# A change to a kernel

A Trainium2 kernel in Tile. Each change is traced through the code before it is run; then its result is given, and at the end why.

## The inputs

From the reference program:

~~~python
kernel_name = 'mk_adaln_attn_ffn_d2_seqx_r4_903e4a'
~~~

The reference program's inputs, by name, type and shape:

~~~text
x: float32 [8, 512, 256]
cond_1024: float32 [8, 256]
L0_cond_weight: float32 [1, 256, 256, 1]
L0_attn_adj_rows: int32 [32768]
L0_attn_adj_cols: int32 [32768]
L0_attn_adj_vals: float32 [32768]
L0_attn_wq: float32 [256, 64]
L0_attn_wk: float32 [256, 64]
L0_attn_wv_w: float32 [256, 256]
L0_attn_wv_b: float32 [256]
L0_attn_qkv_w: float32 [256, 1536]
L0_attn_out_w: float32 [512, 256]
L0_attn_out_b: float32 [256]
L0_attn_conv_w: float32 [8, 1, 33, 1]
L0_cond2_Wx: float32 [256, 1024]
L0_cond2_Wh: float32 [256, 1024]
L0_cond2_b: float32 [1024]
L0_ffn_Wq: float32 [256, 1024]
L0_ffn_bq: float32 [1024]
L0_ffn_Wk: float32 [256, 1024]
L0_ffn_bk: float32 [1024]
L0_ffn_Wv: float32 [256, 1024]
L0_ffn_bv: float32 [1024]
L0_ffn_Wr: float32 [256, 16]
L0_ffn_br: float32 [16]
L0_ffn_Wo: float32 [256, 256]
L0_ffn_bo: float32 [256]
L1_cond_base_up: float32 [256, 256]
L1_cond_base_down: float32 [256, 256]
L1_cond_ln_gamma: float32 [256]
L1_cond_ln_beta: float32 [256]
L1_cond_W1: float32 [256, 256]
L1_cond_bias1: float32 [256]
L1_cond_W2: float32 [256, 8192]
L1_cond_bias2: float32 [8192]
L1_attn_norm_weight: float32 [256]
L1_attn_w_qkv: float32 [3072, 256]
L1_attn_w_out: float32 [256, 1024]
L1_attn_persist_mem: float32 [16, 4, 64]
L1_cond2_Wx: float32 [256, 256]
L1_cond2_Wh: float32 [256, 256]
L1_cond2_b: float32 [256]
L1_ffn_gate_w: float32 [256, 16]
L1_ffn_gate_b: float32 [16]
L1_ffn_shared_wg: float32 [256, 128]
L1_ffn_shared_wu: float32 [256, 128]
L1_ffn_shared_wd: float32 [128, 256]
L1_ffn_experts_wg: float32 [16, 256, 128]
L1_ffn_experts_wu: float32 [16, 256, 128]
L1_ffn_experts_wd: float32 [16, 128, 256]
~~~

## The kernel

This version passes the check below. Parts that the changes do not touch are left out, as marked.

~~~python
from contextlib import ExitStack
import numpy as np
import concourse.bass as bass
import concourse.tile as tile
from concourse import mybir
from concourse.masks import make_causal_mask, make_identity
F32 = mybir.dt.float32
I32 = mybir.dt.int32
U32 = mybir.dt.uint32
AF = mybir.ActivationFunctionType
ALU = mybir.AluOpType
AX = mybir.AxisListType
PSUM = bass.MemoryType.PSUM
DRAM = bass.MemoryType.DRAM
P = 128
B = 8
S = 512
D = 256
E = 32768
NEG = -1.0e30
GT = 16
TB = 128
class State:
    def __init__(self, tc, inp, es):
        self.tc, self.nc, self.inp = tc, tc.nc, inp
        nc = self.nc
        c = es.enter_context(tc.tile_pool(name="const", bufs=1))
        self.ident = c.tile([P, P], F32, name="ident")
        make_identity(nc, self.ident)
        self.ones = c.tile([P, P], F32, name="ones")
        nc.vector.memset(self.ones, 1.0)
        self.cols = c.tile([P, 10], F32, name="cols")
        nc.sync.dma_start(out=self.cols, in_=inp["cols"])
        self.cond = c.tile([B, D], F32, name="cond")
        nc.sync.dma_start(out=self.cond, in_=inp["cond"])
        self.condT = c.tile([P, 2, B], F32, name="condT")
        condp = c.tile([B, D], F32, name="condp")
        nc.sync.dma_start(out=condp, in_=inp["cond_p"])
        self.h0T = c.tile([P, 2, B], F32, name="h0T")
        self.xT = c.tile([P, 2, B, S], F32, name="xT")
        with tc.tile_pool(name="c_ps", bufs=1, space=PSUM) as ps:
            pt = ps.tile([P, 2, B], F32, name="pt")
            for k in range(2):
                nc.tensor.transpose(pt[:, k, :], self.cond[:, k * P : (k + 1) * P], self.ident[:B, :B])
            nc.vector.tensor_copy(self.condT, pt)
            ph = ps.tile([P, 2, B], F32, name="ph")
            for k in range(2):
                nc.tensor.transpose(ph[:, k, :], condp[:, k * P : (k + 1) * P], self.ident[:B, :B])
            nc.vector.tensor_copy(self.h0T, ph)
    def pool(self, es, name, bufs=1, space=None):
        if space is None:
            return es.enter_context(self.tc.tile_pool(name=name, bufs=bufs))
        return es.enter_context(self.tc.tile_pool(name=name, bufs=bufs, space=space))
def bcast_rows(ap, parts, dims, offset=0):
    return bass.AP(ap.tensor, ap.offset + offset, [[0, parts]] + [list(d) for d in dims])
def load_kp(nc, pool, src, name, n, k=2, eng=None):
# ... lines 57 to 59 left out
def nystrom(K, dr, denseT, xgT):
    nc, inp = K.nc, K.inp
    ident, ones = K.ident, K.ones
    mm = nc.tensor.matmul
    H, PR, M = 8, 4, 64
    with ExitStack() as es:
        npool = K.pool(es, "n")
        big = K.pool(es, "n_big", 7)
        sp = K.pool(es, "n_s", 2)
# ... lines 69 to 106 left out
        for pr in range(PR):
# ... lines 108 to 116 left out
        for pr in range(PR):
# ... lines 118 to 144 left out
        rs = npool.tile([P, 1], F32, name="rs")
# ... lines 146 to 153 left out
        X = npool.tile([P, PR, M], F32, name="X")
        nc.vector.tensor_copy(X, a2[:, :, 0, :])
        pX = pairs(X, eyes, "pX")
        XT = npool.tile([P, PR, M], F32, name="XT")
        nc.scalar.copy(XT, pX)
        Z = zp.tile([P, PR, M], F32, name="Z", tag="Z")
        ZT = zp.tile([P, PR, M], F32, name="ZT", tag="ZT")
        nc.vector.tensor_scalar(Z, XT, rs, None, ALU.mult)
        nc.vector.tensor_scalar(ZT, X, rs, None, ALU.mult)
        for it in range(6):
            py = pairs(XT, Z, "py")
            pyt = pairs(Z, XT, "pyt")
            T = zp.tile([P, PR, M], F32, name="T", tag="T")
            YT = zp.tile([P, PR, M], F32, name="YT", tag="YT")
# ... lines 168 to 171 left out
                T = zp.tile([P, PR, M], F32, name="T", tag="T")
# ... lines 173 to 175 left out
            Z = zp.tile([P, PR, M], F32, name="Z", tag="Z")
            ZT = zp.tile([P, PR, M], F32, name="ZT", tag="ZT")
# ... lines 178 to 181 left out
        for pr in range(PR):
# ... lines 183 to 194 left out
        for pr in range(PR):
# ... lines 196 to 237 left out
        pw = pairs(ZT, kv, "pw")
# ... lines 239 to 241 left out
        for pr in range(PR):
            po = pp.tile([P, S], F32, name="po", tag="po")
# ... lines 244 to 253 left out
            pg = ps.tile([P, S], F32, name="pg", tag="mm")
# ... lines 255 to 259 left out
    ident, xT = K.ident, K.xT
    mm = nc.tensor.matmul
    with ExitStack() as es:
        tp = K.pool(es, "a_wt")
        ep = K.pool(es, "a_e", 8)
        sp = K.pool(es, "a_w", 3)
# ... lines 266 to 298 left out
                pd = ps.tile([P, 2, D], F32, name="pd", tag="mm")
# ... lines 300 to 306 left out
                pt = ps.tile([P, 2, 2, P], F32, name="pt", tag="mm")
# ... lines 308 to 312 left out
def edge_sums(K, enc0, ps, pq, dr, alpha):
    nc, inp = K.nc, K.inp
    mm = nc.tensor.matmul
    NE = E // P
    with ExitStack() as es:
        xp = K.pool(es, "x")
        sp = K.pool(es, "x_s", 3)
        rows = xp.tile([P, NE], I32, name="rows")
# ... lines 321 to 326 left out
        half = xp.tile([P, NE], I32, name="half")
# ... lines 328 to 333 left out
        iota = xp.tile([P, 32], F32, name="iota")
        nc.gpsimd.iota(iota, [[1, 32]], base=0, channel_multiplier=0, allow_small_or_imprecise_dtypes=True)
        rf = xp.tile([P, NE], F32, name="rf")
# ... lines 337 to 349 left out
        for dst, w, sc in ((q0, wq, 1.0 / 8.0), (k0, wk, 1.0)):
# ... lines 351 to 372 left out
        GR = 16
# ... lines 374 to 391 left out
        pr = ps.tile([P, S], F32, name="pr", tag="mm")
# ... lines 393 to 395 left out
        nc.vector.tensor_reduce(nmA, pr, AX.X, ALU.max, negate=True)
        nc.scalar.activation(alpha, pr, AF.Exp, bias=nmA, accum_out=smA)
# ... lines 398 to 401 left out
    xT = K.xT
    mm = nc.tensor.matmul
# ... lines 404 to 443 left out
        hT, lw = states()
# ... lines 445 to 460 left out
    for _ in range(5):
# ... lines 462 to 465 left out
    wx = load_kp(nc, wp, inp["lstm_wx"], "wx", 1024)
# ... lines 467 to 479 left out
    ident, xT = K.ident, K.xT
    mm = nc.tensor.matmul
    STT = nc.vector.scalar_tensor_tensor
    XB = GT
    RB = 8
    with ExitStack() as es:
        wp = K.pool(es, "l_w")
        sp = K.pool(es, "l_s", 3)
        rp = K.pool(es, "l_r", 2)
        xp = K.pool(es, "l_xw", 2)
        psx = K.pool(es, "l_px", 1, PSUM)
        psg = K.pool(es, "l_pg", 1, PSUM)
        wx, wh, bias = weights
        h0 = wp.tile([P, 2, B], F32, name="h0")
        nc.vector.tensor_scalar(h0, K.h0T, 2.0, None, ALU.mult)
        pick = ident.rearrange("p (b t) -> p t b", b=B)
# ... lines 496 to 499 left out
        X = sp.tile([P, 4, 2, B], F32, name="X", tag="X")
        nc.vector.memset(X[:, 3], 0.0)
        def project(t0):
            xw = xp.tile([P, 1024], F32, name="xw", tag="xw")
            px = psx.tile([P, 1024], F32, name="px", tag="px")
            xc = xp.tile([P, 2, P], F32, name="xc", tag="xc")
# ... lines 506 to 522 left out
        proj = project(0)
        xw = next(proj)
        for _ in proj:
            pass
        proj = iter(())
        nxt = None
        ring = None
        seed(0, xw)
        E = mybir.EngineType
        es.enter_context(K.tc.manual_schedule(engines={E.PE, E.Activation, E.DVE}))
# ... lines 533 to 535 left out
                ring = rp.tile([P, RB, 2, B], F32, name="ring", tag="ring")
# ... lines 537 to 546 left out
            G = sp.tile([P, 4, 2, 32], F32, name="G", tag="G")
# ... lines 548 to 552 left out
            pr = sp.tile([P, 2, 2, B], F32, name="pr", tag="pr")
            STT(pr, X[:, 0:2], 1.0, X[:, 2:4], ALU.add, ALU.mult)
            X = sp.tile([P, 4, 2, B], F32, name="X", tag="X")
# ... lines 556 to 571 left out
        for _ in extra:
            pass
def routed_heads(K, hT, T):
    nc, inp = K.nc, K.inp
    ident, ones, xT = K.ident, K.ones, K.xT
    mm = nc.tensor.matmul
    NH, NA = 16, 4
    with ExitStack() as es:
        wp = K.pool(es, "f_w")
# ... lines 581 to 584 left out
        sp = K.pool(es, "f_s", 4)
        pj = K.pool(es, "f_pj", 2, PSUM)
# ... lines 587 to 589 left out
        wr = load_kp(nc, wp, inp["moh_wr"], "wr", NH)
# ... lines 591 to 601 left out
        nc.vector.tensor_reduce(nm, lg, AX.X, ALU.max, negate=True)
# ... lines 603 to 605 left out
        top = wp.tile([B, 8], F32, name="top")
        topi = wp.tile([B, 8], U32, name="topi")
        nc.vector.max(out=top, in_=lg)
        nc.vector.max_index(out=topi, in_max=top, in_values=lg)
# ... lines 610 to 634 left out
        pcol = wp.tile([P, 2], F32, name="pcol")
        nc.gpsimd.iota(pcol, [[P, 2]], base=0, channel_multiplier=1, allow_small_or_imprecise_dtypes=True)
# ... lines 637 to 650 left out
        W, Q, V, SM, ET, OT = {}, {}, {}, {}, {}, {}
# ... lines 652 to 726 left out
                pt = ptr.tile([P, 4, P], F32, name="pt", tag="pt")
# ... lines 728 to 736 left out
            po = pj.tile([P, 2, P], F32, name="po", tag="pj")
# ... lines 738 to 744 left out
        def output(b):
            for dc in range(2):
                px = pj.tile([P, S], F32, name="px", tag="pj")
# ... lines 748 to 757 left out
        for n in range(len(units) + 2):
            if n < len(units):
# ... lines 760 to 770 left out
                if n == 9:
                    T.constants(K, wp, pj.tile([64, D], F32, name="ppv", tag="pj"))
# ... lines 773 to 779 left out
class Layer1:
    def __init__(self, K, es, wd):
        nc, inp = K.nc, K.inp
        self.wd = wd
        wp = K.pool(es, "t_w")
        self.down = load_kp(nc, wp, inp["base_down"], "down", D)
        self.up = load_kp(nc, wp, inp["base_upT"], "up", D)
        self.cos = wp.tile([P, S], F32, name="cos")
        self.sin = wp.tile([P, S], F32, name="sin")
        self.pmk = wp.tile([P, 4, 2, 4], F32, name="pmk")
        self.pmkd = wp.tile([P, 4, 2, 16], F32, name="pmkd")
        self.pmo = wp.tile([64, D], F32, name="pmo")
        self.mask = wp.tile([P, 4 + S], F32, name="mask")
        for t, n in ((self.cos, "cos"), (self.sin, "sin"), (self.pmk, "pm_k"), (self.pmkd, "pm_kd")):
            nc.sync.dma_start(out=t, in_=inp[n])
        self.wqkv = load_kp(nc, wp, inp["w_qkvT"], "wqkv", 3072)
        self.wout = load_kp(nc, wp, inp["w_outT"], "wout", D, k=8)
# ... lines 797 to 802 left out
        for pr in range(8):
            nc.tensor.matmul(bank, pmv[:, pr, :], self.wout[:, pr, :], start=(pr == 0), stop=(pr == 7))
        nc.vector.tensor_copy(self.pmo, bank)
def adaptive_hidden(K, hT):
    nc, inp = K.nc, K.inp
    mm = nc.tensor.matmul
    with ExitStack() as es:
        wp = K.pool(es, "d_w")
# ... lines 811 to 831 left out
        pt = ps.tile([P, 2, B], F32, name="pt", tag="ps")
# ... lines 833 to 835 left out
        for m in range(2):
            ph = ps.tile([P, B], F32, name="ph", tag="ps")
# ... lines 838 to 840 left out
def adaptive_weights(K, wd, hT):
    nc, inp = K.nc, K.inp
    mm = nc.tensor.matmul
    with ExitStack() as es:
        sp = K.pool(es, "d_s", 2)
        ps = K.pool(es, "d_ps", 1, PSUM)
        for n in range(16):
# ... lines 848 to 852 left out
            pw = ps.tile([B, S], F32, name="pw", tag="ps")
# ... lines 854 to 860 left out
class Attention:
    def __init__(self, K, T, es):
        self.K, self.T, nc = K, T, K.nc
        yp = self.yp = K.pool(es, "t_y", 1)
        self.eps = yp.tile([P, 1], F32, name="eps")
        nc.vector.memset(self.eps, float(np.finfo(np.float32).eps))
        self.hp = K.pool(es, "t_h", 2)
        self.vp = K.pool(es, "t_v", 3)
        self.qp = K.pool(es, "t_q", 2)
        self.rp = K.pool(es, "t_r", 3)
        self.mp = K.pool(es, "t_m", 9)
        self.ep = K.pool(es, "t_e", 8)
        self.op = K.pool(es, "t_o", 5)
        self.sp = K.pool(es, "t_s", 4)
        self.pmm = K.pool(es, "t_pm", 2, PSUM)
        self.ptr = K.pool(es, "t_pt", 2, PSUM)
        self.psc = K.pool(es, "t_sc", 4, PSUM)
        self.y, self.hn, self.q, self.k, self.v = {}, {}, {}, {}, {}
        self.sm, self.eT, self.oT, self.pme = {}, {}, {}, {}
    def bank(self, shape, name):
        return self.pmm.tile(shape, F32, name=name, tag="mm")
    def adapt(self, b):
        K, T, nc, mm = self.K, self.T, self.K.nc, self.K.nc.tensor.matmul
# ... lines 884 to 887 left out
        for dst, base, lhs, rhs in ((Wd, T.down, 2, 3), (Wu, T.up, 1, 0)):
            pw = self.bank([P, 2, D], "pw")
# ... lines 890 to 899 left out
    def residual(self, b):
        K, nc, mm = self.K, self.K.nc, self.K.nc.tensor.matmul
        y = self.yp.tile([P, 2, S], F32, name="y")
        for m in range(2):
            py = self.bank([P, S], "py")
# ... lines 905 to 909 left out
        K, nc, mm, y = self.K, self.K.nc, self.K.nc.tensor.matmul, self.y
# ... lines 911 to 921 left out
    def rotated(self, b, g, i):
        K, T, nc, mm = self.K, self.T, self.K.nc, self.K.nc.tensor.matmul
# ... lines 924 to 928 left out
        A, R = [], []
# ... lines 930 to 941 left out
    def values(self, b, g):
        T, nc, mm = self.T, self.K.nc, self.K.nc.tensor.matmul
        v = self.v[b, g] = self.vp.tile([P, 4, D], F32, name="v", tag="v")
        for cc in range(2):
            pv = self.bank([P, 2, D], "pv")
            for i in range(2):
                at = (2 * cc + i) * P
# ... lines 949 to 951 left out
    def scores(self, b, g, c):
        T, nc, mm = self.T, self.K.nc, self.K.nc.tensor.matmul
# ... lines 954 to 956 left out
        at = slice(c * P, n)
        lo = 4 if c == 3 else 0
# ... lines 959 to 982 left out
        for a2 in range(2):
            nc.vector.reciprocal(rc[:, 2 * a2 : 2 * a2 + 2], su[:, 2 * a2 : 2 * a2 + 2])
            for a in (2 * a2, 2 * a2 + 1):
                nc.vector.tensor_scalar(sm[a][:, 0:w], sm[a][:, 0:w], rc[:, a : a + 1], None, ALU.mult)
        if g == 0:
            self.pme[b, c] = self.sp.tile([P, 16, 4], F32, name="pme", tag=f"pme{c}", bufs=2)
# ... lines 989 to 991 left out
    def transposes(self, b, g, c):
        K, nc = self.K, self.K.nc
        sm = self.sm.pop((b, g, c))
        eT = self.eT[b, g, c] = []
        for a in range(4):
            pt = self.ptr.tile([P, 4, P], F32, name="pt", tag="pt")
            for j in range(c + 1):
                nc.tensor.transpose(pt[:, j, :], sm[a][:, 4 + j * P : 4 + (j + 1) * P], K.ident)
            t = self.ep.tile([P, 4, P], F32, name="eT", tag="eT")
            (nc.scalar.copy if a == 3 else nc.vector.tensor_copy)(t[:, 0 : c + 1, :], pt[:, 0 : c + 1, :])
            eT.append(t)
    def average(self, b, g, c):
        nc, mm = self.K.nc, self.K.nc.tensor.matmul
        eT, v = self.eT.pop((b, g, c)), self.v[b, g]
        if c == 0:
            self.oT[b, g] = self.op.tile([P, 2, S], F32, name="oT", tag="oT")
        po = self.bank([P, 2, P], "po")
        for pr in range(2):
            for j in range(c + 1):
                for f in range(2):
                    a = 2 * pr + f
                    mm(po[64 * f : 64 * f + 64, pr, :], v[:, j, 64 * a : 64 * a + 64], eT[a][:, j, :], start=(j == 0), stop=(j == c))
        nc.scalar.copy(self.oT[b, g][:, :, c * P : (c + 1) * P], po)
    def output(self, b, dc):
        K, T, nc, mm = self.K, self.T, self.K.nc, self.K.nc.tensor.matmul
        if dc == 0:
            pt = self.bank([64, 4, P], "ptm")
            for c in range(4):
                nc.tensor.transpose(pt[:, c, :], self.pme.pop((b, c)).rearrange("p h m -> p (h m)"), K.ident)
            self.eM = self.yp.tile([64, S], F32, name="eM")
            nc.vector.tensor_copy(self.eM, pt.rearrange("p c q -> p (c q)"))
        o = slice(dc * P, dc * P + P)
        px = self.bank([P, S], "px")
        for g in range(4):
            for pr in range(2):
                mm(px, T.wout[:, 2 * g + pr, o], self.oT[b, g][:, pr, :], start=(g == 0 and pr == 0), stop=False)
        mm(px, T.pmo[:, o], self.eM, start=False, stop=True)
        nc.vector.tensor_tensor(K.xT[:, dc, b, :], px, K.xT[:, dc, b, :], ALU.add)
def l1_attention(K, T):
    with ExitStack() as es:
        A = Attention(K, T, es)
        A.adapt(0)
        A.residual(0)
        A.norm(0)
        for i in (1, 0):
            A.rotated(0, 0, i)
        A.values(0, 0)
        units = [(b, g, c) for b in range(B) for g in range(4) for c in range(4)]
        for n in range(len(units) + 2):
            if n < len(units):
                b, g, c = units[n]
                A.scores(b, g, c)
                nb, ng = (b, g + 1) if g < 3 else (b + 1, 0)
                if nb < B:
                    if c == 0:
                        A.rotated(nb, ng, 1)
                    elif c == 1:
                        A.rotated(nb, ng, 0)
                    elif c == 2:
                        A.values(nb, ng)
                if c == 3 and g < 3 and b + 1 < B:
                    (A.adapt, A.residual, A.norm)[g](b + 1)
            if 0 < n <= len(units):
                A.transposes(*units[n - 1])
            if n > 1:
                A.average(*units[n - 2])
                b, g, c = units[n - 2]
                if b and g == 0 and c < 2:
                    A.output(b - 1, c)
        for dc in range(2):
            A.output(B - 1, dc)
# ... lines 1063 to 1277 stand in the diff
        wp = K.pool(es, "m_w")
        M = Scope()
        M.NT = (2 * B * TB + 16 * (P - 1)) // P
        dr = K.pool(es, "m_dram", 1, DRAM)
        M.xs = [dr.tile([M.NT * P, D], F32, name=f"xs{i}") for i in range(2)]
        M.ys = [dr.tile([M.NT * P, D], F32, name=f"ys{i}") for i in range(2)]
        zero = wp.tile([P, D], F32, name="zero")
        nc.vector.memset(zero, 0.0)
        for i in range(2):
            nc.scalar.dma_start(
                out=M.xs[i].rearrange("(m p) d -> p m d", p=P), in_=zero.unsqueeze(1).to_broadcast([P, M.NT, D])
            )
        M.experts = inp["experts"]
        M.wx = load_kp(nc, wp, inp["rnn_wx"], "wx", 256)
        M.wh = load_kp(nc, wp, inp["rnn_wh"], "wh", 256)
        M.rbias = wp.tile([P, D], F32, name="rbias")
        nc.sync.dma_start(out=M.rbias, in_=inp["rnn_b"].partition_broadcast(P))
        M.wr = load_kp(nc, wp, inp["gate_w"], "wr", 16)
        M.rb = wp.tile([P, 16], F32, name="rb")
        nc.sync.dma_start(out=M.rb, in_=inp["gate_b"].partition_broadcast(P))
        M.wg = load_kp(nc, wp, inp["shared_wg"], "wg", P)
        M.wu = load_kp(nc, wp, inp["shared_wu"], "wu", P)
        M.wd = wp.tile([P, D], F32, name="wd")
        nc.sync.dma_start(out=M.wd, in_=inp["shared_wd"])
        M.iota = wp.tile([P, 16], F32, name="iota")
        M.tile = wp.tile([P, M.NT], F32, name="tile")
        M.pcol = wp.tile([P, 1], F32, name="pcol")
        col = wp.tile([P, P], F32, name="col")
        for t, n, m in ((M.iota, 16, 0), (M.tile, M.NT, 0), (M.pcol, 1, 1), (col, P, 0)):
            nc.gpsimd.iota(t, [[1, n]], base=0, channel_multiplier=m, allow_small_or_imprecise_dtypes=True)
# ... lines 1308 to 1347 stand in the diff
    "ada_w1", "ada_w2", "ada_b2", "ln_gamma", "ln_beta", "base_down", "base_upT",
    "w_qkvT", "w_outT", "cos", "sin", "pm_k", "pm_kd", "pm_v",
    "rnn_wx", "rnn_wh", "rnn_b", "gate_w", "gate_b", "shared_wg", "shared_wu", "shared_wd", "experts",
]
def two_layers_kernel(tc, *args):
    inp, out = dict(zip(NAMES, args)), args[-1]
    with ExitStack() as es:
        K = State(tc, inp, es)
        with tc.tile_pool(name="wd", bufs=1, space=DRAM) as dp, ExitStack() as eh:
            wd = dp.tile([B, 8192], F32, name="wd")
            gT = eh.enter_context(tc.tile_pool(name="gT", bufs=1, side="right")).tile([P, 2, B], F32, name="gT")
            el = eh.enter_context(ExitStack())
            def states():
                hp = eh.enter_context(tc.tile_pool(name="hT", bufs=1, side="right"))
                lw = el.enter_context(tc.tile_pool(name="l_w", bufs=1, side="right"))
                return hp.tile([P, 2, B, S], F32, name="hT"), lw
            with ExitStack() as e0:
                adaptive_hidden(K, gT)
                hT, rest, weights = l0_attention(K, e0, states)
                lstm(K, hT, rest, weights, adaptive_weights(K, wd, gT))
            el.close()
            with ExitStack() as e1:
                T = Layer1(K, e1, wd)
                routed_heads(K, hT, T)
                eh.close()
                l1_attention(K, T)
        rnn_moe(K, out)
def rope_tables():
    d = 64
    inv = np.float32(1.0) / np.power(np.float32(10000.0), np.arange(0, d, 2, dtype=np.float32) / np.float32(d))
    ang = np.tile(np.arange(S, dtype=np.float32)[None, :] * inv.astype(np.float32)[:, None], (4, 1))
    return np.cos(ang), np.sin(ang)
FEATURES = np.arange(D).reshape(4, 2, 32).transpose(1, 0, 2).reshape(D)
def lay_out(i):
    i = {k: np.asarray(v) for k, v in i.items()}
    F = FEATURES
    def two(n):
        v = i[n] if n == "L1_cond_bias1" else i[n][F]
        return v.reshape(2, P).T
    def heads(n):
        return i["L0_ffn_" + n].reshape(D, 16, 64)[F].transpose(1, 0, 2)
    def gates(w):
        w = w.reshape(w.shape[:-1] + (4, 4, 64))
        return w[..., [0, 1, 3, 2], :, :].swapaxes(-2, -3).reshape(w.shape[:-3] + (1024,))
    def rank_major(w):
        w = w.reshape(w.shape[:-1] + (4, D, 8)).swapaxes(-1, -2)
        return np.stack([w[..., n, :, F].transpose(1, 2, 0) if n % 2 == 0 and w.ndim > 3 else w[..., n, :, :][..., F] if n % 2 == 0 else w[..., n, :, :] for n in range(4)], -3).reshape(w.shape[:-3] + (-1,))
# ... lines 1395 to 1403 left out
    for pr in range(8):
        for f in range(2):
            pmvd[f, :, pr, pr, f, :] = pm[2 * pr + f].T
# ... lines 1407 to 1409 left out
    return dict(
# ... lines 1411 to 1422 left out
        weightT=i["L0_cond_weight"][0, :, :, 0].T,
# ... lines 1424 to 1429 left out
        rows=i["L0_attn_adj_rows"],
# ... lines 1431 to 1459 left out
        experts=np.concatenate(
# ... lines 1461 to 1468 left out
def kernel(**inputs):
# ... lines 1470 to 1474 left out
    for name in NAMES:
        a = np.ascontiguousarray(laid[name])
        arrays[f"in_{name}_dram"] = a
        args.append(nc.dram_tensor(f"in_{name}_dram", a.shape, mybir.dt.from_np(a.dtype), kind="ExternalInput").ap())
    args.append(nc.dram_tensor("out_0_dram", (B, S, D), F32, kind="ExternalOutput").ap())
# ... lines 1480 to 1483 left out
~~~

## The check

Each version is built for the chip and then run in the instruction-level simulator with its race detector on. The run must end, and the outputs must be finite and agree with the reference within bounds. A version can fail by a data race, a semaphore race, a deadlock, NaN or inf, wrong values, a read of memory that it has not written, or a refusal by the build. The simulator fills memory that was never written with NaN and refuses most reads of bytes that still belong to an earlier tile. Tile gives a tile its slot at its first write; tiles of one tag take their slots in the order in which the code first writes them, while other ready work may be reordered; a deadlock over slots is found when the kernel is built. The race detector takes semaphore waits and drains, with what follows from them, as order. Queue order serves between TensorE's matmuls and transposes, except in the row-tile case below; on another engine it does not order a compute instruction's write after an earlier compute instruction's read, whatever the distance. It also counts as data races, when nothing orders them, two engines on one PSUM bank and 32-partition quadrant, reads included; two matmuls from different row tiles of one tiling mode into one bank and quadrant; and two Pool instructions in which different Q7 cores both read or both write the same 16 partitions, the cores being counted from each operand's start partition. A wait on an engine's compute instruction covers its earlier compute instructions. Most reads of SBUF or PSUM bytes last written under another tensor's name are refused, padding included.

## Change 1, to the kernel above

~~~diff
--- before.py
+++ after.py
@@ -1063,215 +1063,273 @@
 class Scope:
     pass
 XB = 16
-RB = 8
-def rnn_project(K, M, t0):
-    nc, mm = K.nc, K.nc.tensor.matmul
-    xc = M.xp.tile([P, 2, P], F32, name="xc", tag="xc")
+NB = S // TB
+def chunk_x(K, M, n):
+    xc = M.hp.tile([P, 2, P], F32, name="xc", tag="xc")
     for k in range(2):
-        nc.vector.tensor_copy(xc[:, k].rearrange("p (b t) -> p b t", b=B), K.xT[:, k, :, t0 : t0 + XB])
-    yield
-    px = M.psx.tile([P, D], F32, name="px", tag="px")
-    for k in range(2):
-        mm(px, xc[:, k], M.wx[:, k, :], start=(k == 0), stop=(k == 1))
-        yield
-    M.nxt = M.xp.tile([P, D], F32, name="xw", tag="xw")
-    nc.vector.tensor_tensor(M.nxt, px, M.rbias, ALU.add)
-    yield
+        K.nc.gpsimd.tensor_copy(xc[:, k].rearrange("p (b t) -> p b t", b=B), K.xT[:, k, :, n * XB : (n + 1) * XB])
+    return xc
+def rnn_project(K, M):
+    for n in range(1, S // XB):
+        xc = chunk_x(K, M, n)
+        yield 0
+        px = M.psx.tile([P, D], F32, name="px", tag="px")
+        for k in range(2):
+            K.nc.tensor.matmul(px, xc[:, k], M.wx[:, k, :], start=(k == 0), stop=(k == 1))
+            if k == 1:
+                M.later(lambda n=n, px=px: K.nc.vector.tensor_tensor(M.xw[:, n, :], px, M.rbias, ALU.add))
+            yield 1
 def rnn_seed(K, M, t):
     pick = K.ident.rearrange("p (b t) -> p t b", b=B)
     for j in range(4):
-        K.nc.tensor.matmul(M.pg[t % 2][32 * j : 32 * j + B], pick[:, t % XB, :], M.xw[:, 64 * j : 64 * j + 64], start=True, stop=False)
+        K.nc.tensor.matmul(
+            M.pg[t % 2][32 * j : 32 * j + B], pick[:, t % XB, :], M.xw[:, t // XB, 64 * j : 64 * j + 64], start=True, stop=False
+        )
 def rnn_step(K, M, t):
     nc, mm = K.nc, K.nc.tensor.matmul
-    at = t % RB
+    at = t % XB
     if at == 0:
-        M.last, M.ring = M.ring, M.rg.tile([P, RB, 2, 32], F32, name="ring", tag="ring")
-    if t % TB == 0:
-        M.hc = M.tp.tile([P, 2, B * TB], F32, name="hc", tag="hc")
-        M.hx = M.tp.tile([P, 2, B * TB], F32, name="hx", tag="hx")
+        M.last, M.ring = M.ring, M.rg.tile([P, XB, 2, 32], F32, name="ring", tag="ring")
     pg = M.pg[t % 2]
     for k in range(2):
-        hp = K.h0T[:, k, :] if t == 0 else (M.ring[:, at - 1, k, 0:B] if at else M.last[:, RB - 1, k, 0:B])
+        hp = K.h0T[:, k, :] if t == 0 else (M.ring[:, at - 1, k, 0:B] if at else M.last[:, XB - 1, k, 0:B])
         for j in range(4):
             mm(pg[32 * j : 32 * j + B], hp, M.wh[:, k, 64 * j : 64 * j + 64], start=False, stop=(k == 1))
+    if t + 1 < S:
+        rnn_seed(K, M, t + 1)
     h = M.hp.tile([P, 64], F32, name="h", tag="h")
     nc.scalar.activation(h, pg, AF.Tanh)
     nc.vector.transpose(M.ring[:, at].rearrange("p k b -> p (k b)"), h)
-    if t + 1 < S:
-        if t % XB == 0 and t + XB < S:
-            M.proj = rnn_project(K, M, t + XB)
-        next(M.proj, None)
-        if t % XB == XB - 1:
-            M.xw = M.nxt
-        rnn_seed(K, M, t + 1)
-    if at == RB - 1:
-        lo = (t - at) % TB
+class Experts:
+    NE = 16
+    def __init__(self, K, M, nb):
+        self.K, self.M, self.nb = K, M, nb
+        self.xs, self.ys = M.xs[nb % 2], M.ys[nb % 2]
+        self.hr, self.acc = [], []
+        self.top, self.topi = self.rp("top", [8, 8]), self.rp("topi", [8, 8], U32)
+    def rp(self, name, shape, dt=F32):
+        return self.M.rp.tile([P] + shape, dt, name=name, tag=name)
+    def chunk(self, c, ring):
+        K, M, NE = self.K, self.M, self.NE
+        nc, mm, later = K.nc, K.nc.tensor.matmul, M.later
+        t0 = self.nb * TB + c * XB
+        hT = M.hp.tile([P, 2, B, XB], F32, name="hT", tag="hT")
         for k in range(2):
-            h3 = M.ring[:, :, k, 0:B].rearrange("p t b -> p b t")
-            hc = M.hc[:, k].rearrange("p (b t) -> p b t", b=B)[:, :, lo : lo + RB]
-            hx = M.hx[:, k].rearrange("p (b t) -> p b t", b=B)[:, :, lo : lo + RB]
-            nc.gpsimd.tensor_copy(hc, h3)
-            nc.gpsimd.tensor_tensor(hx, K.xT[:, k, :, t - at : t + 1], h3, ALU.add)
-def moe_block(K, M, t0):
-    nc = K.nc
-    mm = nc.tensor.matmul
-    NE, NT = 16, M.NT
-    nb = (t0 // TB) % 2
-    hc, hx, xs, ys = M.hc, M.hx, M.xs[nb], M.ys[nb]
-    yield
-    pr = M.pgu.tile([P, B, NE], F32, name="pr", tag="gu")
-    for c in range(B):
+            nc.gpsimd.tensor_copy(hT[:, k], ring[:, :, k, 0:B].rearrange("p t b -> p b t"))
+        xc = chunk_x(K, M, t0 // XB)
+        hk = [hT[:, k].rearrange("p b t -> p (b t)") for k in range(2)]
+        yield 0
+        yield 0
+        pr = M.pd.tile([P, NE], F32, name="pr", tag="pd")
         for k in range(2):
-            mm(pr[:, c, :], hc[:, k, c * P : (c + 1) * P], M.wr[:, k, :], start=(k == 0), stop=(k == 1))
-        yield
-    rl = M.rp.tile([P, B, NE], F32, name="rl", tag="rl")
-    nc.vector.tensor_tensor(rl, pr, M.rb.unsqueeze(1).to_broadcast([P, B, NE]), ALU.add)
-    nc.scalar.activation(rl, rl, AF.Sigmoid)
-    top = M.rp.tile([P, B, 8], F32, name="top", tag="top")
-    topi = M.rp.tile([P, B, 8], U32, name="topi", tag="topi")
-    for c in range(B):
-        nc.vector.max(out=top[:, c, :], in_=rl[:, c, :])
-        nc.vector.max_index(out=topi[:, c, :], in_max=top[:, c, :], in_values=rl[:, c, :])
-        yield
-    ti = M.rp.tile([P, B, 2], F32, name="ti", tag="ti")
-    nc.vector.tensor_copy(ti, topi[:, :, 0:2])
-    rs = M.rp.tile([P, B], F32, name="rs", tag="rs")
-    tw = M.rp.tile([P, B, 2], F32, name="tw", tag="tw")
-    nc.vector.tensor_tensor(rs, top[:, :, 0], top[:, :, 1], ALU.add)
-    nc.vector.reciprocal(rs, rs)
-    nc.vector.tensor_tensor(tw, top[:, :, 0:2], rs.unsqueeze(2).to_broadcast([P, B, 2]), ALU.mult)
-    yield
-    oh = [M.rp.tile([P, B, NE], F32, name=f"oh{i}", tag=f"oh{i}") for i in range(2)]
-    for i in range(2):
-        nc.vector.tensor_tensor(oh[i], M.iota.unsqueeze(1).to_broadcast([P, B, NE]), ti[:, :, i : i + 1].to_broadcast([P, B, NE]), ALU.is_equal)
-    both = M.rp.tile([P, B, NE], F32, name="both", tag="both")
-    nc.vector.tensor_tensor(both, oh[0], oh[1], ALU.add)
-    run = M.rp.tile([P, B + 1, NE], F32, name="run", tag="run")
-    nc.vector.memset(run[:, 0, :], 0.0)
-    for c in range(B):
-        nc.vector.tensor_tensor(run[:, c + 1, :], run[:, c, :], both[:, c, :], ALU.add)
-        yield
-    pk = M.pgu.tile([P, B + 1, NE], F32, name="pk", tag="gu")
-    mm(pk[:, 0:B, :].rearrange("p c e -> p (c e)"), M.before, both.rearrange("p c e -> p (c e)"), start=True, stop=False)
-    mm(pk[:, 0:B, :].rearrange("p c e -> p (c e)"), K.ones, run[:, 0:B, :].rearrange("p c e -> p (c e)"), start=False, stop=True)
-    mm(pk[:, B, :], K.ones, run[:, B, :], start=True, stop=True)
-    yield
-    ni = M.rp.tile([P, NE], I32, name="ni", tag="ni")
-    nt = M.rp.tile([P, NE], F32, name="nt", tag="nt")
-    end = M.rp.tile([P, NE], F32, name="end", tag="end")
-    nc.vector.tensor_scalar(ni, pk[:, B, :], 127.0, None, ALU.add)
-    nc.vector.tensor_scalar(ni, ni, 7, None, ALU.arith_shift_right)
-    nc.vector.tensor_copy(nt, ni)
-    nc.vector.tensor_tensor_scan(end, K.ones[:, 0:NE], nt, 0.0, ALU.mult, ALU.add)
-    base = M.rp.tile([P, NE], F32, name="base", tag="base")
-    nc.vector.tensor_tensor(base, end, nt, ALU.subtract)
-    nc.vector.tensor_scalar(base, base, float(P), None, ALU.mult)
-    rk = M.rp.tile([P, B, NE], F32, name="rk", tag="rk")
-    nc.vector.tensor_tensor(rk, pk[:, 0:B, :], base.unsqueeze(1).to_broadcast([P, B, NE]), ALU.add)
-    yield
-    row = M.rp.tile([P, B, 2], I32, name="row", tag="row")
-    rf = M.rp.tile([P, B, 2], F32, name="rf", tag="rf")
-    for i in range(2):
-        nc.vector.tensor_tensor(oh[i], oh[i], rk, ALU.mult)
-        nc.vector.tensor_reduce(rf[:, :, i], oh[i], AX.X, ALU.add)
-    nc.vector.tensor_copy(row, rf)
-    le = M.rp.tile([P, NT, NE], F32, name="le", tag="le")
-    nc.vector.tensor_tensor(le, end.unsqueeze(1).to_broadcast([P, NT, NE]), M.tile.unsqueeze(2).to_broadcast([P, NT, NE]), ALU.is_le)
-    ex = M.rp.tile([P, NT], F32, name="ex", tag="ex")
-    nc.vector.tensor_reduce(ex, le, AX.X, ALU.add)
-    nc.vector.tensor_scalar(ex, ex, float(NE - 1), float(P), ALU.min, ALU.mult)
-    wrow = M.rp.tile([P, NT], I32, name="wrow", tag="wrow")
-    nc.vector.tensor_scalar(wrow, ex, M.pcol, None, ALU.add)
-    yield
-    for c in range(B):
+            mm(pr, hk[k], M.wr[:, k, :], start=(k == 0), stop=(k == 1))
         pt = M.pxt.tile([P, 2, P], F32, name="pt", tag="xt")
         for k in range(2):
-            nc.tensor.transpose(pt[:, k, :], hc[:, k, c * P : (c + 1) * P], K.ident)
-        hr = M.sp.tile([P, D], F32, name="hr", tag="hr")
-        nc.scalar.copy(hr, pt.rearrange("p k t -> p (k t)"))
+            nc.tensor.transpose(pt[:, k, :], hk[k], K.ident)
+        hr = M.ap.tile([P, D], F32, name="hr", tag="hr", bufs=18)
+        self.hr.append(hr)
+        rl = M.sp.tile([P, NE], F32, name="rl", tag="rl")
+        def logits():
+            nc.vector.tensor_tensor(rl, pr, M.rb, ALU.add)
+            nc.scalar.activation(rl, rl, AF.Sigmoid)
+            nc.scalar.copy(hr, pt.rearrange("p k t -> p (k t)"))
+        later(logits)
+        pw = M.pgu.tile([P, 2, P], F32, name="pw", tag="gu")
+        mm(pw[:, 0], M.wg[:, 0, :], hk[0], start=True, stop=False)
+        yield 1
+        mm(pw[:, 0], M.wg[:, 1, :], hk[1], start=False, stop=True)
+        for k in range(2):
+            mm(pw[:, 1], M.wu[:, k, :], hk[k], start=(k == 0), stop=(k == 1))
+        a = M.sp.tile([P, P], F32, name="a", tag="a")
+        def act():
+            nc.scalar.activation(a, pw[:, 0], AF.Sigmoid)
+            nc.vector.max(out=self.top[:, c, :], in_=rl)
+            nc.vector.max_index(out=self.topi[:, c, :], in_max=self.top[:, c, :], in_values=rl)
+            nc.vector.tensor_tensor(a, pw[:, 0], a, ALU.mult)
+        later(act)
+        yield 1
+        later(lambda: nc.vector.tensor_tensor(a, pw[:, 1], a, ALU.mult))
+        yield 0
+        yield 0
+        pd = M.pd.tile([P, D], F32, name="pd", tag="pd")
+        mm(pd, a, M.wd, start=True, stop=False)
+        yield 1
+        pj = pd.rearrange("p (j k r) -> p k j r", j=4, k=2)
+        for k in range(2):
+            mm(pj[:, k], xc[:, k], K.ident, start=False, stop=(k == 1))
+        acc = M.ap.tile([P, D], F32, name="acc", tag="acc", bufs=22)
+        self.acc.append(acc)
+        later(
+            lambda: nc.vector.tensor_tensor(
+                acc.rearrange("p (j k r) -> p j k r", j=4, k=2),
+                pd.rearrange("p (j k r) -> p j k r", j=4, k=2),
+                hr.rearrange("p (k j r) -> p j k r", j=4, k=2),
+                ALU.add,
+            )
+        )
+        yield 1
+    def rank(self):
+        K, M, NE, NT, rp, top = self.K, self.M, self.NE, self.M.NT, self.rp, self.top
+        nc, mm, C = K.nc, K.nc.tensor.matmul, TB // XB
+        ti = rp("ti", [C, 2])
+        nc.vector.tensor_copy(ti, self.topi[:, :, 0:2])
+        oh = [rp(f"oh{i}", [C, NE]) for i in range(2)]
         for i in range(2):
+            nc.vector.tensor_tensor(
+                oh[i], M.iota.unsqueeze(1).to_broadcast([P, C, NE]), ti[:, :, i : i + 1].to_broadcast([P, C, NE]), ALU.is_equal
+            )
+        yield 0
+        both = rp("both", [C, NE])
+        nc.vector.tensor_tensor(both, oh[0], oh[1], ALU.add)
+        run, half = rp("run", [C + 1, NE]), rp("half", [C + 1, NE])
+        nc.vector.memset(run[:, 0, :], 0.0)
+        nc.vector.tensor_copy(run[:, 1 : C + 1, :], both)
+        yield 0
+        src, dst = run, half
+        for d in (1, 2, 4):
+            nc.vector.tensor_copy(dst[:, 0:d, :], src[:, 0:d, :])
+            nc.vector.tensor_tensor(dst[:, d:, :], src[:, d:, :], src[:, 0 : C + 1 - d, :], ALU.add)
+            src, dst = dst, src
+            if d == 2:
+                yield 0
+        run = src
+        yield 0
+        pk = M.pd.tile([P, C + 1, NE], F32, name="pk", tag="pd")
+        mm(pk[:, 0:C, :].rearrange("p c e -> p (c e)"), M.before, both.rearrange("p c e -> p (c e)"), start=True, stop=False)
+        mm(pk[:, 0:C, :].rearrange("p c e -> p (c e)"), K.ones, run[:, 0:C, :].rearrange("p c e -> p (c e)"), start=False, stop=True)
+        mm(pk[:, C, :], K.ones, run[:, C, :], start=True, stop=True)
+        yield 0
+        ni, nt, end, base = rp("ni", [NE], I32), rp("nt", [NE]), rp("end", [NE]), rp("base", [NE])
+        nc.vector.tensor_scalar(ni, pk[:, C, :], 127.0, None, ALU.add)
+        nc.vector.tensor_scalar(ni, ni, 7, None, ALU.arith_shift_right)
+        nc.vector.tensor_copy(nt, ni)
+        yield 0
+        nc.vector.tensor_tensor_scan(end, K.ones[:, 0:NE], nt, 0.0, ALU.mult, ALU.add)
+        nc.vector.tensor_tensor(base, end, nt, ALU.subtract)
+        nc.vector.tensor_scalar(base, base, float(P), None, ALU.mult)
+        yield 0
+        rk = rp("rk", [C, NE])
+        nc.vector.tensor_tensor(rk, pk[:, 0:C, :], base.unsqueeze(1).to_broadcast([P, C, NE]), ALU.add)
+        self.row, rf = rp("row", [C, 2], I32), rp("rf", [C, 2])
+        for i in range(2):
+            nc.vector.tensor_tensor(oh[i], oh[i], rk, ALU.mult)
+            nc.vector.tensor_reduce(rf[:, :, i], oh[i], AX.X, ALU.add)
+            if i == 0:
+                yield 0
+        nc.vector.tensor_copy(self.row, rf)
+        group = f"scatter{self.nb}"
+        for c in range(C):
+            for i in range(2):
+                w = nc.gpsimd.indirect_dma_start(
+                    out=self.xs[:, :],
+                    out_offset=bass.IndirectOffsetOnAxis(ap=self.row[:, c, i : i + 1], axis=0),
+                    in_=self.hr[c],
+                    in_offset=None,
+                )
+                K.tc.declare_no_dep(w.ins, group=group, reason="rows of their own")
+                K.tc.add_to_no_dep_group(group, w.ins)
+        yield 0
+        le = M.rp.tile([P, NT, NE], F32, name="le", tag="le", bufs=1)
+        nc.vector.tensor_tensor(le, end.unsqueeze(1).to_broadcast([P, NT, NE]), M.tile.unsqueeze(2).to_broadcast([P, NT, NE]), ALU.is_le)
+        yield 0
+        ex = rp("ex", [NT])
+        nc.vector.tensor_reduce(ex, le, AX.X, ALU.add)
+        yield 0
+        nc.vector.tensor_scalar(ex, ex, float(NE - 1), float(P), ALU.min, ALU.mult)
+        self.wrow = rp("wrow", [NT], I32)
+        nc.vector.tensor_scalar(self.wrow, ex, M.pcol, None, ALU.add)
+        rs = rp("rs", [C])
+        self.tw = rp("tw", [C, 2])
+        nc.vector.tensor_tensor(rs, top[:, :, 0], top[:, :, 1], ALU.add)
+        yield 0
+        nc.vector.reciprocal(rs, rs)
+        nc.vector.tensor_tensor(self.tw, top[:, :, 0:2], rs.unsqueeze(2).to_broadcast([P, C, 2]), ALU.mult)
+        yield 0
+    def tiles(self):
+        K, M, NT = self.K, self.M, self.M.NT
+        nc, mm, later = K.nc, K.nc.tensor.matmul, M.later
+        W, X, G, A, T = {}, {}, {}, {}, {}
+        def fetch(m):
+            W[m] = M.wp.tile([P, 768], F32, name="w", tag="w")
             nc.gpsimd.indirect_dma_start(
-                out=xs[:, :], out_offset=bass.IndirectOffsetOnAxis(ap=row[:, c, i : i + 1], axis=0), in_=hr, in_offset=None
+                out=W[m], out_offset=None, in_=M.experts, in_offset=bass.IndirectOffsetOnAxis(ap=self.wrow[:, m : m + 1], axis=0)
             )
-        yield
-    acc = M.ap.tile([P, B, D], F32, name="acc", tag="acc")
-    for n in range(2):
-        ph = []
-        for w in (M.wg, M.wu):
-            p_ = M.pgu.tile([P, 512], F32, name="p_", tag="gu")
-            for k in range(2):
-                mm(p_, w[:, k, :], hc[:, k, n * 512 : (n + 1) * 512], start=(k == 0), stop=(k == 1))
-            ph.append(p_)
-            yield
-        a = M.sp.tile([P, 512], F32, name="a", tag="a")
-        nc.scalar.activation(a, ph[0], AF.Sigmoid)
-        nc.vector.tensor_tensor(a, ph[0], a, ALU.mult)
-        nc.vector.tensor_tensor(a, ph[1], a, ALU.mult)
-        for c in range(4):
-            pd = M.pd.tile([P, D], F32, name="pd", tag="pd")
-            at = 4 * n + c
-            mm(pd, a[:, c * P : (c + 1) * P], M.wd, start=True, stop=False)
-            for k in range(2):
-                mm(pd.rearrange("p (j k r) -> p k j r", j=4, k=2)[:, k], hx[:, k, at * P : (at + 1) * P], K.ident, start=False, stop=(k == 1))
-            nc.scalar.copy(acc[:, at, :], pd)
-            yield
-    W, X, A = {}, {}, {}
-    def fetch(m):
-        W[m] = M.wp.tile([P, 768], F32, name="w", tag="w")
-        nc.gpsimd.indirect_dma_start(
-            out=W[m], out_offset=None, in_=M.experts, in_offset=bass.IndirectOffsetOnAxis(ap=wrow[:, m : m + 1], axis=0)
-        )
-        x = M.sp.tile([P, D], F32, name="x", tag="x")
-        nc.sync.dma_start(out=x, in_=xs[m * P : (m + 1) * P, :])
-        X[m] = x
-    def turn(m):
-        pt = M.pxt.tile([P, 2, P], F32, name="pt", tag="xt")
-        x = X.pop(m)
+            X[m] = M.sp.tile([P, D], F32, name="x", tag="x")
+            nc.sync.dma_start(out=X[m], in_=self.xs[m * P : (m + 1) * P, :])
+        def turn(m, k):
+            if k == 0:
+                T[m] = M.pxt.tile([P, 2, P], F32, name="pt", tag="xt")
+            nc.tensor.transpose(T[m][:, k, :], X[m][:, k * P : (k + 1) * P], K.ident)
+            if k == 1:
+                pt = T.pop(m)
+                X[m] = M.sp.tile([P, 2, P], F32, name="xT", tag="xT")
+                later(lambda: nc.scalar.copy(X[m], pt))
+        def gate(m, k):
+            if k == 0:
+                G[m] = M.pgu.tile([P, 2, P], F32, name="pg", tag="gu")
+            mm(G[m].rearrange("p g i -> p (g i)"), X[m][:, k, :], W[m][:, k * D : (k + 1) * D], start=(k == 0), stop=(k == 1))
+            if k == 1:
+                X.pop(m)
+                later(lambda: act(m, G.pop(m)))
+        def act(m, pg):
+            a = A[m] = M.sp.tile([P, P], F32, name="ea", tag="ea")
+            nc.scalar.activation(a, pg[:, 0, :], AF.Sigmoid)
+            nc.vector.tensor_tensor(a, pg[:, 0, :], a, ALU.mult)
+            nc.vector.tensor_tensor(a, pg[:, 1, :], a, ALU.mult)
+        def back(m):
+            pa = M.pd.tile([P, P], F32, name="pa", tag="pd")
+            nc.tensor.transpose(pa, A.pop(m), K.ident)
+            aT = A[m] = M.sp.tile([P, P], F32, name="aT", tag="aT")
+            later(lambda: nc.vector.tensor_copy(aT, pa))
+        def down(m):
+            py = M.pd.tile([P, D], F32, name="py", tag="pd")
+            mm(py, A.pop(m), W.pop(m)[:, 2 * D : 3 * D], start=True, stop=True)
+            def keep():
+                y = M.sp.tile([P, D], F32, name="y", tag="y")
+                nc.scalar.copy(y, py)
+                nc.sync.dma_start(out=self.ys[m * P : (m + 1) * P, :], in_=y)
+            later(keep)
+        for m in range(3):
+            fetch(m)
+        yield 1
         for k in range(2):
-            nc.tensor.transpose(pt[:, k, :], x[:, k * P : (k + 1) * P], K.ident)
-        X[m] = M.sp.tile([P, 2, P], F32, name="xT", tag="xT")
-        nc.scalar.copy(X[m], pt)
-    def gate(m):
-        pg = M.pgu.tile([P, 2, P], F32, name="pg", tag="gu")
-        xT = X.pop(m)
-        for k in range(2):
-            mm(pg.rearrange("p g i -> p (g i)"), xT[:, k, :], W[m][:, k * D : (k + 1) * D], start=(k == 0), stop=(k == 1))
-        a = M.sp.tile([P, P], F32, name="ea", tag="ea")
-        nc.scalar.activation(a, pg[:, 0, :], AF.Sigmoid)
-        nc.vector.tensor_tensor(a, pg[:, 0, :], a, ALU.mult)
-        nc.vector.tensor_tensor(a, pg[:, 1, :], a, ALU.mult)
-        A[m] = a
-    def down(m):
-        pa = M.pd.tile([P, P], F32, name="pa", tag="pd")
-        nc.tensor.transpose(pa, A.pop(m), K.ident)
-        aT = M.sp.tile([P, P], F32, name="aT", tag="aT")
-        nc.vector.tensor_copy(aT, pa)
-        py = M.pd.tile([P, D], F32, name="py", tag="pd")
-        mm(py, aT, W.pop(m)[:, 2 * D : 3 * D], start=True, stop=True)
-        y = M.sp.tile([P, D], F32, name="y", tag="y")
-        nc.scalar.copy(y, py)
-        nc.sync.dma_start(out=ys[m * P : (m + 1) * P, :], in_=y)
-    for n in range(NT + 4):
-        if n < NT:
-            fetch(n)
-        if 0 <= n - 2 < NT:
-            turn(n - 2)
-        yield
-        if 0 <= n - 3 < NT:
-            gate(n - 3)
-        yield
-        if 0 <= n - 4 < NT:
-            down(n - 4)
-        yield
-    for c in range(B):
-        for i in range(2):
-            y = M.sp.tile([P, D], F32, name="yg", tag="yg")
-            nc.gpsimd.indirect_dma_start(
-                out=y, out_offset=None, in_=ys[:, :], in_offset=bass.IndirectOffsetOnAxis(ap=row[:, c, i : i + 1], axis=0)
-            )
-            nc.vector.scalar_tensor_tensor(acc[:, c, :], y, tw[:, c, i : i + 1], acc[:, c, :], ALU.mult, ALU.add)
-        nc.sync.dma_start(out=M.out[c, t0 : t0 + TB, :], in_=acc[:, c, :])
-        yield
+            turn(0, k)
+        yield 1
+        for m in range(NT + 2):
+            for n in range(3):
+                if n < 2 and m < NT:
+                    gate(m, n)
+                    if m + 1 < NT:
+                        turn(m + 1, n)
+                    yield 1
+                if n == 2:
+                    if 0 <= m - 2 < NT:
+                        down(m - 2)
+                    if 0 <= m - 1 < NT:
+                        back(m - 1)
+                    if m + 3 < NT:
+                        fetch(m + 3)
+                    yield 1
+    def collect(self):
+        K, M, nc = self.K, self.M, self.K.nc
+        C, Y = TB // XB, {}
+        for c in range(C + 2):
+            if c < C:
+                for i in range(2):
+                    y = Y[c, i] = M.sp.tile([P, D], F32, name="yg", tag="yg", bufs=6)
+                    nc.gpsimd.indirect_dma_start(
+                        out=y, out_offset=None, in_=self.ys[:, :], in_offset=bass.IndirectOffsetOnAxis(ap=self.row[:, c, i : i + 1], axis=0)
+                    )
+            yield 0
+            yield 0
+            if c > 1:
+                acc = self.acc[c - 2]
+                for i in range(2):
+                    nc.vector.scalar_tensor_tensor(acc, Y.pop((c - 2, i)), self.tw[:, c - 2, i : i + 1], acc, ALU.mult, ALU.add)
+                    if i == 0:
+                        yield 0
+                t0 = self.nb * TB + (c - 2) * XB
+                nc.sync.dma_start(out=M.out[:, t0 : t0 + XB, :], in_=acc)
 def rnn_moe(K, out):
     nc, inp = K.nc, K.inp
     with ExitStack() as es:
@@ -1308,40 +1366,73 @@
         M.before = wp.tile([P, P], F32, name="before")
         nc.vector.tensor_scalar(M.before, col, M.pcol, None, ALU.is_gt)
         M.out = out
-        M.xp = K.pool(es, "m_xw", 2)
-        M.tp = K.pool(es, "m_t", 2)
+        M.xw = wp.tile([P, S // XB, D], F32, name="xw")
         M.rp = K.pool(es, "m_r", 2)
-        M.sp = K.pool(es, "m_s", 3)
-        M.wp = K.pool(es, "m_e", 5)
+        M.sp = K.pool(es, "m_s", 4)
+        M.wp = K.pool(es, "m_e", 7)
         M.ap = K.pool(es, "m_a", 2)
-        M.rg = K.pool(es, "m_rg", 6)
+        M.rg = K.pool(es, "m_rg", 3)
         M.hp = K.pool(es, "m_h", 2)
         M.psx = K.pool(es, "m_px", 1, PSUM)
         psg = K.pool(es, "m_pg", 1, PSUM)
         M.pg = [psg.tile([P, 64], F32, name=f"pg{i}") for i in range(2)]
         for t in M.pg:
             nc.vector.memset(t, 0.0)
-        M.ring = None
-        for _ in rnn_project(K, M, 0):
-            pass
-        M.xw, M.proj = M.nxt, iter(())
-        rnn_seed(K, M, 0)
         M.pxt = K.pool(es, "m_xt", 1, PSUM)
         M.pgu = K.pool(es, "m_gu", 2, PSUM)
         M.pd = K.pool(es, "m_pd", 2, PSUM)
-        work = iter(())
-        for t0 in range(0, S, TB):
-            for t in range(t0, t0 + TB):
+        M.ring = None
+        xc = chunk_x(K, M, 0)
+        px = M.psx.tile([P, D], F32, name="px", tag="px")
+        for k in range(2):
+            nc.tensor.matmul(px, xc[:, k], M.wx[:, k, :], start=(k == 0), stop=(k == 1))
+        nc.vector.tensor_tensor(M.xw[:, 0, :], px, M.rbias, ALU.add)
+        due = []
+        M.later = due.append
+        rnn_seed(K, M, 0)
+        E = mybir.EngineType
+        def consume():
+            now = due[:]
+            due.clear()
+            for f in now:
+                f()
+        def advance(queue):
+            while queue:
+                used = next(queue[0], None)
+                if used is not None:
+                    return used
+                queue.pop(0)
+            return 0
+        big, ranks, chunks, gathers = [rnn_project(K, M)], [], [], []
+        def ranked(x):
+            yield from x.rank()
+            big.append(tiled(x))
+        def tiled(x):
+            yield from x.tiles()
+            gathers.append(x.collect())
+        with K.tc.manual_schedule(engines={E.PE, E.Activation, E.DVE}):
+            for t in range(S):
+                at = t % XB
+                if t % TB == 0:
+                    blk = Experts(K, M, t // TB)
                 rnn_step(K, M, t)
-                next(work, None)
-                if t % 2:
-                    next(work, None)
-            for _ in work:
-                pass
-            work = moe_block(K, M, t0)
-            next(work)
-        for _ in work:
-            pass
+                consume()
+                advance(ranks)
+                advance(gathers)
+                advance(chunks) or advance(big)
+                if at == XB - 1:
+                    chunks.append(blk.chunk(t % TB // XB, M.ring))
+                    if t % TB == TB - 1:
+                        def late(x=blk):
+                            yield from x.chunk(TB // XB - 1, M.ring)
+                            ranks.append(ranked(x))
+                        chunks[-1] = late()
+            while chunks or ranks or big or gathers:
+                consume()
+                advance(ranks)
+                advance(gathers)
+                advance(chunks) or advance(big)
+            consume()
 NAMES = [
     "x", "cond", "cond_p", "cols", "weightT", "qkv_w", "out_w", "wq", "wk", "wv_w", "conv", "rows", "cols_i", "vals",
     "lstm_wx", "lstm_wh", "lstm_b", "moh_w", "moh_b", "moh_wr", "moh_br", "moh_wo",
~~~

### Trace

1. Hunk list.
 - Helpers: `RB = 8` goes. `chunk_x` copies 16 time steps of `K.xT` on Pool into tag `xc`. `rnn_project` becomes one generator writing `M.xw[:, n, :]` for n = 1..31 through `M.later`.
 - `rnn_step`: ring of 16 entries, tag `ring`; the seed now comes before the tanh.
 - `Experts.chunk`: tags `hT`, `xc`, `rl`, `a`, `hr` (18), `acc` (22); PSUM tags `pd`, `xt`, `gu`.
 - `rank`: tags in `M.rp`, with `pk` under `pd`; scatters in a no-dep group.
 - `tiles`: `w` (7), `x`, `xT`, `ea`, `aT`, `y`; PSUM `xt`, `gu`, `pd`.
 - `collect`: `yg` (6), output DMA.
 - `rnn_moe`: pool sizes, `manual_schedule` on PE, Activation and DVE, four queues, `late`.

2. Space. PSUM: `m_px` 1, `m_pg` 2, `m_xt` 1, `m_gu` 2, `m_pd` 2 make 8 banks, exactly full. SBUF per partition, in KiB: constants with xT about 36, `m_w` about 42 (xw is 32), `m_r` about 12, `m_s` about 18 plus 6 for `yg`, `m_e` 21, hr and acc 40, rings 12, `m_h` under 5. The sum is near 192, against about 208 usable in the Trainium skill's SBUF page. It fits by more than 5 KiB.

3. Operands. `chunk_x` and the hT copies on Pool touch only SBUF. Matmul outputs stay within a bank: `pk` is 9·16·4 = 576 bytes, `pd` 1 KiB. The two groups in `pk` run one after the other over disjoint columns, so the second start clears no sum still being added to. The output DMA pairs `M.out[:, t0 : t0 + XB, :]`, shape [8,16,256], with `acc`, [128,256]. The element counts agree, and partition b·16+t matches the (b, t) order of hT. The Trainium skill does not say whether the builder takes unequal ranks; this stays a small risk.

4. Projection timing. xw[1] has its matmuls at t = 1 and 2 and its add at t = 3, and is read by the seed for t = 16, issued in step 15. The generator has 31·3 = 93 yields. It gets 16 by t = 15 and then 12 per 16 steps, always ahead of need. It finishes at t = 120.

5. Chunk cadence. The yields of `chunk` are 0,0,1,1,0,0,1,1. A chunk appended at phase 15 runs its eight slices at phases 0..7 and ends at phase 8. `advance(chunks) or advance(big)` then gives `big` a turn at phases 0,1,4,5,8..15, twelve turns in 16 steps.

6. The last chunk of a block: which ring does `late` read? At t = 127, `chunks[-1] = late()` only creates a generator. The advance for that iteration has already run. At t = 128 `rnn_step` executes `M.last, M.ring = M.ring, M.rg.tile(...)` and writes entry 0. Only then does `next` start `late`, which evaluates `x.chunk(TB // XB - 1, M.ring)`. It gets ring 8, of which only entry 0 is written. The copy `ring[:, :, k, 0:B]` covers all 16 entries, so entries 1..15 still hold the bytes of ring 5, the earlier user of that slot with three buffers. That would be a refused read in the simulator. The other chunks pass `M.ring` as an argument at phase 15 and get the right ring. A fault at run time; the build comes before it.

7. Block 0 in `big`. Late runs 128..135 and ends at 136. `rank` has 13 yields, t = 137..149, and at t = 150 `tiled` is queued. Phases 6 and 7 belong to the chunk, so `tiles` starts at t = 152. `M.NT` = 4080 // 128 = 31. Turns: 1 fetches, 2 turns tile 0, then n = 0,1,2 for each m: n = 2 falls on turns 5, 8, 11 and so on. At t = 160 (turn 9) n = 0 and at t = 161 n = 1, so `xt` is closed before the chunk's slice 3 at t = 162, and `consume` has emitted its copy. Block 0 alone is sound there.

8. What of block 1's rank against block 0's tiles on tag `pd`, two buffers? Turns by t = 159 are 8, and seven groups of 12 bring 92 by t = 271. Turn 92 = 5 + 3·29, so t = 271 is m = 29, n = 2. It issues `down(27)`, writing `py`, and `back(28)`, writing `pa`, both under `pd`. Block 1's late ends at 264 and rank starts at 265. Its five first slices put `pk` at t = 269, ni at 270, base at 271. The slice at t = 272 holds `nc.vector.tensor_tensor(rk, pk[:, 0:C, :], ...)`, the last read of `pk`.

9. At t = 271, therefore, `pk` holds one slot, `py` takes the other, and `pa` needs a third. `py` is freed by `nc.scalar.copy(y, py)`, deferred by `later(keep)` to `consume` at t = 272. That copy stands on Activation behind the tanh of step 272. The tanh waits for the matmuls of step 272, which stand on PE behind the transpose into `pa`. `pk` is freed by the `rk` operation, on DVE behind the ring transpose of step 272, which waits for the same tanh. All three engines are under `manual_schedule`, so none of these can be pulled forward. That is a closed cycle.

10. Tag `xt`, one buffer, block 1. `tiles` yields 2 + 93 + 2 = 97 times. Turns 93..97 of block 0 fall at 272, 273, 276, 277, 280, and at 281 it ends; the same call moves to block 1, queued at 278. Block 1's turns then give n = 0 at 283, 286 and 289. At t = 289 `turn(3, 0)` opens `T[3]`. At t = 290 the chunk's slice 3 writes `pt` with `tag="xt"`, while the second transpose into `T[3]` comes only at t = 292 on PE. A second closed cycle, independent of the first.

11. Remaining places. W: five live tiles against 7. `x`: fetched three ahead, within 4 buffers. gu: pw's last read is emitted at phase 5 before that phase's big turn, so two buffers serve in block 0. `hr` 18 covers two blocks of 8.

12. Weighing. Steps 9 and 10 each give a wait over slots that the forced engine order cannot undo, and such a deadlock is found at build. Step 6 gives a certain stale read, but only once a simulation starts. The forecast is a deadlock at build, with the stale ring read as the alternative if the slots were somehow granted.

Verdict before the run: it deadlocks (chance of passing: 3 in 100).

### Result

The version deadlocked.

~~~text
DeadlockException: Deadlock detected!
Tile xc_44846 (needed by I-44847, InstTensorCopy from kernel.py::1070) is waiting for a slot of tag 'xc' (without tag= or offset=, a tile's tag is its name) of pool 'm_h' (bufs=2); all of that tag's slots are held by xc_43965, xc_44411.
Tile pa_43933 (needed by I-43934, InstMatmult from kernel.py::1281) is waiting for a slot of tag 'pd' of pool 'm_pd' (bufs=2); all of that tag's slots are held by pk_43875, py_43931.
If the tiles on a line above must be live at the same time, raise bufs= for their tag or give some of them another tag.
  line 1571, in kernel: with tile.TileContext(nc) as tc:
~~~

## Trying a fix

Steps 8 and 9 found this: `pk_43875` and `py_43931` hold both `pd` slots while `pa_43933` waits; `xc_44846` starves behind the stalled PE. `pk` needs a slot outside `pd`; folding `m_px` into a two-buffer `xt` supplies it and mends step 10. Step 6's ring gets captured.

~~~diff
--- before.py
+++ after.py
@@ -1074,5 +1074,5 @@
         xc = chunk_x(K, M, n)
         yield 0
-        px = M.psx.tile([P, D], F32, name="px", tag="px")
+        px = M.pxt.tile([P, D], F32, name="px", tag="xt")
         for k in range(2):
             K.nc.tensor.matmul(px, xc[:, k], M.wx[:, k, :], start=(k == 0), stop=(k == 1))
@@ -1195,5 +1195,5 @@
         run = src
         yield 0
-        pk = M.pd.tile([P, C + 1, NE], F32, name="pk", tag="pd")
+        pk = M.pxt.tile([P, C + 1, NE], F32, name="pk", tag="xt")
         mm(pk[:, 0:C, :].rearrange("p c e -> p (c e)"), M.before, both.rearrange("p c e -> p (c e)"), start=True, stop=False)
         mm(pk[:, 0:C, :].rearrange("p c e -> p (c e)"), K.ones, run[:, 0:C, :].rearrange("p c e -> p (c e)"), start=False, stop=True)
@@ -1374,15 +1374,14 @@
         M.rg = K.pool(es, "m_rg", 3)
         M.hp = K.pool(es, "m_h", 2)
-        M.psx = K.pool(es, "m_px", 1, PSUM)
         psg = K.pool(es, "m_pg", 1, PSUM)
         M.pg = [psg.tile([P, 64], F32, name=f"pg{i}") for i in range(2)]
         for t in M.pg:
             nc.vector.memset(t, 0.0)
-        M.pxt = K.pool(es, "m_xt", 1, PSUM)
+        M.pxt = K.pool(es, "m_xt", 2, PSUM)
         M.pgu = K.pool(es, "m_gu", 2, PSUM)
         M.pd = K.pool(es, "m_pd", 2, PSUM)
         M.ring = None
         xc = chunk_x(K, M, 0)
-        px = M.psx.tile([P, D], F32, name="px", tag="px")
+        px = M.pxt.tile([P, D], F32, name="px", tag="xt")
         for k in range(2):
             nc.tensor.matmul(px, xc[:, k], M.wx[:, k, :], start=(k == 0), stop=(k == 1))
@@ -1424,6 +1423,6 @@
                     chunks.append(blk.chunk(t % TB // XB, M.ring))
                     if t % TB == TB - 1:
-                        def late(x=blk):
-                            yield from x.chunk(TB // XB - 1, M.ring)
+                        def late(x=blk, ring=M.ring):
+                            yield from x.chunk(TB // XB - 1, ring)
                             ranks.append(ranked(x))
                         chunks[-1] = late()
~~~

PSUM stays at 8 banks. In `xt`, `big` holds one tile, `px` or `T`; the other slot serves the chunk's `pt` over phases 2 to 3 or `pk` from phase 13 to 0, never both. `pd` then peaks at `py` plus `pa`. `late` reads the full ring. What remains is a race or wrong value that the deadlock hid, chiefly in the scatters' no-dependency group; a pass is likelier. Chance of passing: 80 in 100.

The patched version passed the check.

The pass confirms that no slot deadlock is left and that the output DMA's shapes are taken; no version was run on a chip. It does not test the second `xt` buffer or `ring=M.ring` alone, nor show why `xc_44846` waits. The patch cures the fault and adds no needless order. It gives up only the projection's own bank: `px`, `pk`, `T` and `pt` now share two. The printed code shows no other place to mend.

## Why change 1 failed

The rule that decides is the check's own: a tile gets its slot at its first write, and a tag's slots come free only through the last accesses of earlier tiles. Under `manual_schedule`, where it orders the engines concerned and no other slot of the tag can come free, a freeing read that is emitted later, behind work that waits for the blocked engine, can never come.

Before the change, one generator, `moe_block`, did the ranking before any `down`, `pk` stood under `gu`, and `rnn_moe` forced no engine order.

On a chip. The build stops while the instructions are being ordered, so no program exists and nothing reaches a chip.

The trace in hindsight. The forecast was right, and steps 8 and 9 decided it. The counts hold: 13 yields in `rank`, 97 in `tiles`, turn 92 at t = 271.

Step 10's cycle on `xt` (t = 289 to 292) holds by the code but was not run. The patched version lacks it, since `xt` has two buffers. Step 6's late read of `M.ring` also holds and was not run; the default argument removes it. The build stopped before step 3's doubt about the output DMA's shapes was settled. The patched version keeps that line and passes, which settles it for the check.

To carry over. When generators interleaved under `manual_schedule` share a tag, in PSUM or in SBUF, count the tiles live at the steps where their phases meet, including reads put off by `later`, and do so for a second block whose `rank` overlaps the first block's `tiles`.
